# A change to a kernel

A Trainium2 kernel in Tile. Each change is traced through the code before it is run; then its result is given, and at the end why.

## The inputs

From the reference program:

~~~python
kernel_name = 'mk_adj_resnorm_d2_adj_1024_38a92d'
def setup_inputs(seed: int = 0):
    np.random.seed(seed)
    _w = jnp.asarray
    def _rec_inputs():
        import jax
        import jax.numpy as jnp
        _gk = jax.random.key(seed)
        x = -0.0003929 + 0.9999 * jax.random.normal(jax.random.fold_in(_gk, 1), (32, 512, 1024), jnp.float32)
        _w = (1.0 + jnp.arange(512, dtype=jnp.float32)) ** -0.5
        _w = _w / _w.mean()
        _pij = jnp.clip(0.0625 * _w[:, None] * _w[None, :], 0.0, 1.0)
        _a = jax.random.uniform(jax.random.fold_in(_gk, 2), (512, 512)) < _pij
        _a = jnp.logical_or(_a, jnp.swapaxes(_a, -1, -2))
        _a = jnp.logical_or(_a, jnp.eye(512, dtype=bool))
        _af = _a.astype(jnp.float32)
        _af = _af * jax.random.uniform(jax.random.fold_in(_gk, 3), (512, 512), jnp.float32, 0.05, 0.198159)
        adj = _af
        return x, adj
    x, adj = _rec_inputs()
    def _L0_gnn_setup():
        import jax, jax.numpy as jnp
        import numpy as np
        NEG_SLOPE = 0.01
        key = jax.random.key(seed)
        k1, k2, k3, k4, k5 = jax.random.split(key, 5)
        B, C, N, O = (32, 512, 1024, 512)
        x = jax.random.normal(k1, (B, C, N), dtype=jnp.float32)
        wq = jax.random.normal(k2, (C,), dtype=jnp.float32) * (1.0 / np.sqrt(C))
        wk = jax.random.normal(k3, (C,), dtype=jnp.float32) * (1.0 / np.sqrt(C))
        wm = jax.random.normal(k4, (O, C), dtype=jnp.float32) * (1.0 / np.sqrt(C))
        bm = jax.random.normal(k5, (O,), dtype=jnp.float32) * 0.01
        return {'x': x, 'wq': wq, 'wk': wk, 'wm': wm, 'bm': bm}
    _L0_gnn_all = _L0_gnn_setup()
    _L0_gnn_in = {k: v for k, v in _L0_gnn_all.items() if k in ('wq', 'wk', 'bm', )}
    del _L0_gnn_all
    def _L1_gnn_setup():
        import jax, jax.numpy as jnp
        import numpy as np
        DIM = 199
        K_HOP = 3
        def _khop_support(n, k):
            A = np.eye(n, dtype=np.float64)
            idx = np.arange(n)
            A[idx, (idx + 1) % n] = 1.0
            A[(idx + 1) % n, idx] = 1.0
            S = np.linalg.matrix_power(A, k)
            return (S > 0).astype(np.float32)
        key = jax.random.key(seed)
        kx, kk = jax.random.split(key)
        batch, n, f = (256, DIM, 1024)
        x = jax.random.normal(kx, (batch, n, f), dtype=jnp.float32)
        support = jnp.asarray(_khop_support(n, K_HOP))
        limit = float(np.sqrt(6.0 / (n + n)))
        kernel = jax.random.uniform(kk, (n, n), minval=-limit, maxval=limit, dtype=jnp.float32)
        bias = jnp.zeros((f,), dtype=jnp.float32)
        return {'x': x, 'support': support, 'kernel': kernel, 'bias': bias}
    _L1_gnn_all = _L1_gnn_setup()
    _L1_gnn_in = {k: v for k, v in _L1_gnn_all.items() if k in ('bias', )}
    del _L1_gnn_all
    return {
        "x": x,
        "adj": adj,
        "L0_gnn_wq": _L0_gnn_in["wq"],
        "L0_gnn_wk": _L0_gnn_in["wk"],
        "L0_gnn_bm": _L0_gnn_in["bm"],
        "L1_gnn_bias": _L1_gnn_in["bias"],
    }
~~~

## The kernel

This version passes the check below. Parts that the changes do not touch are left out, as marked.

~~~python
from contextlib import ExitStack
import concourse.bass as bass
import concourse.tile as tile
from concourse import mybir
from concourse.masks import make_identity
from concourse._compat import with_exitstack
F32 = mybir.dt.float32
BF16 = mybir.dt.bfloat16
I8 = mybir.dt.int8
U32 = mybir.dt.uint32
AF = mybir.ActivationFunctionType
ALU = mybir.AluOpType
AX = mybir.AxisListType
NEG_SLOPE = 0.01
EPS = 1e-5
# ... lines 16 to 28 left out
):
    nc = tc.nc
    P = 128
    B, C, N = x.shape
    CT = C // P
    NT = N // P
    H = 512
# ... lines 36 to 41 stand in the diff
    NB = N // R + 1
    LAST = N - (NB - 1) * R
# ... lines 44 to 55 stand in the diff
    mhalf = const.tile([P, 1], F32, name="mhalf")
    nc.vector.memset(mhalf, -0.5)
    adj_sb = const.tile([P, CT, C], F32, name="adj_sb")
    nc.sync.dma_start(out=adj_sb, in_=adj.rearrange("(r p) c -> p r c", p=P))
    xall = const.tile([P, 3, CT, N], F32, name="x")
    yall = const.tile([P, CT, N], F32, name="y")
    vall = const.tile([P, CT, N], F32, name="v")
    vec = vall[0 : 3 * CT, CT - 1, 0:P]
    for i, a in enumerate((wq, wk, bm)):
        nc.scalar.dma_start(
# ... lines 66 to 72 stand in the diff
        p0 = half * G
        nc.gpsimd.affine_select(
            out=tri[p0 : p0 + G, 0, :], in_=tri[p0 : p0 + G, 0, :], pattern=[[-2, G]],
            compare_op=ALU.is_ge, fill=0.0, base=half * RH, channel_multiplier=1,
        )
# ... lines 78 to 82 left out
    for row, i in ((0, 0), (G, 1)):
# ... lines 84 to 91 left out
    nc.vector.tensor_scalar(nel, el, -1.0, None, ALU.mult)
    first = const.tile([P, 2 * N - P], BF16, name="first")
    nc.vector.memset(first, TINY)
    nc.gpsimd.affine_select(
        out=first, in_=first, pattern=[[-1, 2 * N - P]], compare_op=ALU.is_ge,
# ... lines 97 to 103 stand in the diff
    for row in (0, G):
        nc.vector.memset(zs[row : row + 1, :, C + 1 : ZW], 0.0)
    xs, vs = {}, {}
    for b in range(B):
        xs[b] = xall[:, b % 3]
        vs[b] = vall if b < B - 2 else xall[:, (b - 1) % 3]
    def load(b, ct):
        nc.sync.dma_start(out=xs[b][:, ct, :], in_=x[b, ct * P : (ct + 1) * P, :])
# ... lines 112 to 160 stand in the diff
        nc.vector.tensor_tensor(a21, a11, a21, ALU.subtract)
    quarters = {
        "A11": a11, "A12": a12, "A22": a22,
        "S1": ws[:, 0], "S2": ws[:, 1], "S3": a21, "S4": ws[:, 2],
    }
    lq = const.tile([P, 2 * NB * G], F32, name="lq")
    lw = lq.rearrange("p (k g) -> p k g", g=G)
    rows = const.tile([P, NT, 3 * ZW], F32, name="rows")
    info = {}
    ranks = {}
    due = {}
    us = {}
    ops = {}
    zps = {}
    tabs = {}
    tds = {}
# ... lines 177 to 218 stand in the diff
        nc.vector.tensor_reduce(qmax, mx[:, 0:P], AX.X, ALU.max)
        nc.vector.tensor_scalar(bw, nel, qmax, None, ALU.mult)
        if to == "v":
            qs = vall[:, b, :]
            nc.scalar.copy(qs, qb)
            qb = qs
# ... lines 225 to 227 left out
        td = tdb[b % 2]
        rank = single.tile([P, NT], F32, name=f"rank_{b}", tag="rank")
        ranki = single.tile([P, NT], U32, name=f"ranki_{b}", tag="ranki")
        sgn = single.tile([P, NT], F32, name=f"sgn_{b}", tag="sgn")
        ranks[b] = (rank, ranki)
        tds[b] = td
# ... lines 234 to 245 stand in the diff
            )
        if turned is None:
            turned = some
        if not turned:
            return
        n0, n1 = turned[0], turned[-1] + 1
        nc.vector.tensor_scalar(ranki[:, n0:n1], rank[:, n0:n1], 3.0, None, ALU.mult)
    def send(b, nt):
        td, ranki = tds[b], ranks[b][1]
        sc = nc.gpsimd.indirect_dma_start(
            out=td[:, :],
            out_offset=bass.IndirectOffsetOnAxis(ap=ranki[:, nt : nt + 1], axis=0),
            in_=zrow[:, nt, :],
            in_offset=None,
            bounds_check=3 * N - 3,
            oob_is_err=False,
        )
        tc.declare_no_dep(sc.ins, group=f"sc_{b}", reason="ranks are distinct")
# ... lines 264 to 270 stand in the diff
    def share(b):
        qs, kc, sgn, qmax = info[b]
        half = single.tile([P, NT], U32, name=f"half_{b}", tag="half")
        nc.vector.tensor_scalar(half, sgn, -0.25, 0.25 * N - 0.25, ALU.mult, ALU.add)
        idx = single.tile([P, NT], U32, name=f"idx_{b}", tag="idx")
        nc.vector.tensor_scalar(idx, half, 2.0, None, ALU.mult)
        t = single.tile([P, 2, NT], F32, name=f"tk_{b}", tag="tk")
        nc.vector.tensor_scalar(t[:, 0, :], kc, qmax, 0.0, ALU.add, ALU.min)
        nc.vector.tensor_scalar(t[:, 1, :], kc, qmax, 0.0, ALU.add, ALU.max)
        tl = single.tile([P, NT], F32, name=f"tl_{b}", tag="tl")
        nc.vector.scalar_tensor_tensor(tl, t[:, 0, :], NEG_SLOPE, t[:, 1, :], ALU.mult, ALU.add)
        ac = single.tile([P, NT, 3], F32, name=f"ac_{b}", tag="ac")
        nc.scalar.activation(ac[:, :, 1], t[:, 0, :], AF.Exp, scale=1.0 - NEG_SLOPE)
        nc.scalar.activation(ac[:, :, 2], t[:, 1, :], AF.Exp, scale=NEG_SLOPE - 1.0)
        info[b] = (idx, ac, kc, tl)
    def fetch(b):
        zd = tds[b].rearrange("(s u) c -> s u c", u=3)
        full = zd[0 : (NB - 1) * R, 0, :].rearrange("(j q p) c -> q p j c", q=2, p=RH)
        for half in range(2):
# ... lines 290 to 301 stand in the diff
        bw = bws[b]
        if part == 0:
            w = single.tile([P, 2, NB], F32, name=f"w_{b}", tag="w")
            tabs[b] = w
        w = tabs[b]
        some = ((NB - 2, NB), (0, 2)) if part == 0 else ((0, NB - 2), (2, NB))
        for i, (j0, j1) in enumerate(some):
            nc.scalar.activation(
                w[:, i, j0:j1], zs[:, j0:j1, 0], AF.Exp,
                bias=bw[:, i : i + 1], scale=el[:, i : i + 1],
            )
        for i, (j0, j1) in enumerate(some):
            if part == 1:
                j0, j1 = max(j0, 1), min(j1, NB - 1)
            k = j0 - 1 if i == 0 else NB - 1 + j0
            by.tensor_tensor(
                lw[:, k : k + j1 - j0],
                tri[:, i, :].unsqueeze(1).to_broadcast([P, j1 - j0, G]),
                w[:, i, j0:j1].unsqueeze(2).to_broadcast([P, j1 - j0, G]),
                ALU.mult,
            )
        if part == 1:
            ends = w.rearrange("p i j -> p (i j)")[:, 0 : 2 * NB : 2 * NB - 1]
# ... lines 325 to 353 stand in the diff
        nc.gpsimd.indirect_dma_start(
            out=rows[:, mt, :],
            out_offset=None,
            in_=tds[b].rearrange("(s u) c -> s (u c)", u=3),
            in_offset=bass.IndirectOffsetOnAxis(ap=idx[:, mt : mt + 1], axis=0),
            bounds_check=N,
            oob_is_err=False,
        )
    def own(b, k0=0, k1=NT):
        idx, ac, kc, tl = info[b]
# ... lines 364 to 374 left out
    def norm(b, k0=0, k1=NT):
        idx, ac, kc, tl = info[b]
# ... lines 377 to 385 left out
    def shares(b, k0=0, k1=NT):
        own(b, k0, k1)
        norm(b, k0, k1)
    def scale(b, some):
        g, ra = mixes[b]
        for k in some:
            u = g[:, k, 1, 1 : C + 1]
            nc.scalar.activation(u, u, AF.Copy, scale=ra[:, k, 1:2])
    def gain(b, some):
        g, ra = mixes[b]
        for i in (2, 0):
            for k in some:
                u = g[:, k, 1, 1 : C + 1]
                nc.vector.scalar_tensor_tensor(
                    u, g[:, k, i, 1 : C + 1], ra[:, k, i : i + 1], u, ALU.mult, ALU.add
                )
        for k in some:
            us.setdefault(b, []).append(g[:, k, 1, 1 : C + 1])
    def stats(key, t):
        who = "_".join(str(i) for i in key)
        st = small.tile([P, NH, 6], F32, name=f"st_{who}", tag="st")
        for h in range(NH):
            nc.vector.bn_stats(st[:, h, :], t[:, h * H : (h + 1) * H])
        mv = small.tile([P, 2], F32, name=f"mv_{who}", tag="mv")
        nc.vector.bn_aggr(mv, st)
        due[key] = [t, mv]
    def root(*key):
        mv = due[key][1]
        rs = small.tile([P, 1], F32, name="rs_" + "_".join(str(i) for i in key), tag="rs")
        nc.gpsimd.tensor_scalar(rs, mv[:, 1:2], EPS, None, ALU.add)
        nc.gpsimd.tensor_tensor(rs, rs, mhalf, ALU.pow)
        due[key].append(rs)
    def shift(*key):
        t, mv, rs = due[key]
        nb = small.tile([P, 1], F32, name="nb_" + "_".join(str(i) for i in key), tag="nb")
        nc.vector.scalar_tensor_tensor(nb, mv[:, 0:1], -1.0, rs, ALU.mult, ALU.mult)
        due[key].append(nb)
    def apply(*key, by=None):
        t, mv, rs, nb = due.pop(key)
        if by is None:
# ... lines 426 to 452 stand in the diff
        "T3": y1[:, :, hi], "T4": y1[:, :, lo],
    }
    def part(b, name):
        if name in parts:
# ... lines 457 to 462 left out
    def sums(b, *some):
        for name in some:
            of, less = {
                "T1": ("Y12", "Y11"), "T2": ("Y22", "T1"), "T3": ("Y22", "Y12"), "T4": ("Y21", "T2"),
            }[name]
            nc.vector.tensor_tensor(part(b, name), part(b, of), part(b, less), ALU.subtract)
# ... lines 469 to 477 stand in the diff
                    part(b, y)[:, a, :], start=first and a == 0, stop=a == CT // 2 - 1,
                    skip_group_check=not first,
# ... lines 480 to 494 stand in the diff
        what = {
            "p1": ("A", "u", lo, False), "p5": ("B", "v", hi, False), "u2": ("A", "u", hi, False),
# ... lines 497 to 503 stand in the diff
    def roots(b, *some):
        for mt in some:
            root(1, b, mt)
    def ready(b, *some):
        for mt in some:
            shift(1, b, mt)
        for mt in some:
            apply(1, b, mt)
# ... lines 512 to 525 stand in the diff
            elif i % 2:
                read(names[i // 2])
            if i == 2:
                sums(b, "T3")
# ... lines 530 to 532 left out
    def last(b):
        parted = {}
        def half(mt, h):
            if mt not in parted:
                parted[mt] = small.tile([P, NH, 6], F32, name=f"st_1_{b}_{mt}", tag="st")
            nc.vector.bn_stats(parted[mt][:, h, :], vs[b][:, mt, h * H : (h + 1) * H])
        def whole(mt):
            half(mt, 0)
            mv = small.tile([P, 2], F32, name=f"mv_1_{b}_{mt}", tag="mv")
            nc.vector.bn_aggr(mv, parted[mt])
            due[1, b, mt] = [vs[b][:, mt], mv]
            root(1, b, mt)
        def done(mt):
            shift(1, b, mt)
            t, mv, rs, nb = due.pop((1, b, mt))
            nc.scalar.activation(t[:, lo], t[:, lo], AF.Identity, bias=nb, scale=rs)
            nc.vector.tensor_scalar(t[:, hi], t[:, hi], rs, nb, ALU.mult, ALU.add)
            for some in (lo, hi):
                nc.sync.dma_start(out=out[b, mt * P : (mt + 1) * P, some], in_=t[:, some])
        def after(i):
# ... lines 553 to 562 left out
            if i in (12, 13):
                whole(i - 10)
            if i == 12:
                ready(b, 0, 1)
        rest(b, after)
# ... lines 568 to 707 stand in the diff
        weigh(1, 1)
        gain(0, (0, 1))
        table(1, 2)
        gain(0, (2, 3))
        table(1, 3)
        peak(2)
        shares(0, NT // 2, NT)
        scale(0, range(NT // 2, NT))
# ... lines 716 to 793 stand in the diff
        s, mid, old = B - 2, B - 1, B - 3
        weigh(mid, 0, by=nc.gpsimd)
        for mt in range(NT // 2, NT):
            pick(s, mt)
        stats1(old, 0, 1)
        table(mid, 0, by=nc.vector)
        roots(old, 0, 1)
        table(mid, 1, by=nc.vector)
        weigh(mid, 1)
        table(mid, 2, by=nc.vector)
        stats1(old, 2)
        ready(old, 0)
        table(mid, 3, by=nc.vector)
# ... lines 807 to 809 left out
        table(mid, 4, by=nc.vector)
# ... lines 811 to 814 left out
        table(mid, 5)
        ready(old, 3)
        share(mid)
        gain(s, (4, 5))
        scale(s, (6, 7))
# ... lines 820 to 836 stand in the diff
            if i in (3, 9):
                k = (i - 3) * 2 // 3
                shares(mid, k, k + NT // 2)
                scale(mid, range(k, k + NT // 2))
            if i in (5, 7):
                gain(mid, (i - 5, i - 4))
            if i == 9:
# ... lines 844 to 855 stand in the diff
        opening()
        for s in range(1, B - 2):
            slot(s)
        end()
# ... lines 860 to 873 left out
    for i, (shape, dtype) in enumerate(_OUTS):
# ... lines 875 to 881 left out
~~~

## The check

Each version is built for the chip and then run in the instruction-level simulator with its race detector on. The run must end, and the outputs must be finite and agree with the reference within bounds. A version can fail by a data race, a semaphore race, a deadlock, NaN or inf, wrong values, a read of memory that it has not written, or a refusal by the build. The simulator fills memory that was never written with NaN and refuses most reads of bytes that still belong to an earlier tile. Tile gives a tile its slot at its first write; tiles of one tag take their slots in the order in which the code first writes them, while other ready work may be reordered; a deadlock over slots is found when the kernel is built.

## Change 1, to the kernel above

~~~diff
--- before.py
+++ after.py
@@ -36,6 +36,8 @@
     NH = N // H
     CE = C // 2 + 1
     ZW = C + 2
+    ZB = ZW + 1
+    SC = 32.0
     G = P // 2
     RH = 60
     R = 2 * RH
@@ -44,12 +46,10 @@
     TL = 48
     NS = 2 * ((NB - 1) * RH + TL)
     const = ctx.enter_context(tc.tile_pool(name="const", bufs=1))
-    tpool = ctx.enter_context(tc.tile_pool(name="tpool", bufs=3))
-    junk = ctx.enter_context(tc.tile_pool(name="junk", bufs=1))
+    tpool = ctx.enter_context(tc.tile_pool(name="tpool", bufs=2))
     small = ctx.enter_context(tc.tile_pool(name="small", bufs=3))
     single = ctx.enter_context(tc.tile_pool(name="single", bufs=1))
-    ps_mm = ctx.enter_context(tc.tile_pool(name="ps_mm", bufs=3, space=bass.MemoryType.PSUM))
-    ps_t = ctx.enter_context(tc.tile_pool(name="ps_t", bufs=1, space=bass.MemoryType.PSUM))
+    ps = ctx.enter_context(tc.tile_pool(name="ps", bufs=1, space=bass.MemoryType.PSUM))
     dram = ctx.enter_context(tc.tile_pool(name="dram", bufs=1, space=bass.MemoryType.DRAM))
     ident = const.tile([P, P], F32, name="ident")
     make_identity(nc, ident)
@@ -66,7 +66,10 @@
             out=vec[i * CT : (i + 1) * CT, :], in_=a.rearrange("(t p) -> t p", p=P)
         )
     nbm = const.tile([P, CT], F32, name="nbm")
-    bias_bc = const.tile([P, N], F32, name="bias_bc")
+    seeds = const.tile([P, 2, H], BF16, name="seeds")
+    nc.vector.memset(seeds, 0.0)
+    ones = const.tile([P, 1], BF16, name="ones")
+    nc.vector.memset(ones, 1.0)
     tri = const.tile([P, 2, G], F32, name="tri")
     nc.vector.memset(tri, 1.0)
     for half in range(2):
@@ -97,7 +100,7 @@
         fill=0.0, base=N - P - 1, channel_multiplier=1,
     )
     zrow = const.tile([P, NT, ZW], F32, name="zrow")
-    zs = const.tile([P, NB, ZW], F32, name="zs")
+    zs = const.tile([P, NB, ZB], F32, name="zs")
     nc.vector.memset(zs, 0.0)
     nc.vector.memset(zs[:, :, 0:1], FAR)
     nc.vector.memset(zs[:, :, C + 1 : ZW], 1.0)
@@ -112,49 +115,64 @@
     for b in range(3):
         for ct in range(CT):
             load(b, ct)
-        if b == 0:
-            nc.sync.dma_start(out=bias_bc, in_=bias.partition_broadcast(P))
+        if b == 1:
+            nc.sync.dma_start(out=yall[:, 0], in_=bias.partition_broadcast(P))
     tdb = [dram.tile([3 * NS, ZW], F32, name=f"td{i}", tag=f"td{i}") for i in range(2)]
     for td in tdb:
         nc.sync.dma_start(
-            out=td.rearrange("(s u) c -> s u c", u=3)[N:NS, 0, :], in_=zs[P + N - NS : P, 0, :]
+            out=td.rearrange("(s u) c -> s u c", u=3)[N:NS, 0, :], in_=zs[P + N - NS : P, 0, 0:ZW]
         )
         odd = td.rearrange("(s w u) c -> s w (u c)", w=2, u=3)
         for r in range(0, NS // 2, P):
             n = min(P, NS // 2 - r)
             nc.sync.dma_start(
-                out=odd[r : r + n, 1, ZW : 3 * ZW],
-                in_=zs[0:n, 0:2, :].rearrange("p j c -> p (j c)"),
+                out=odd[r : r + n, 1, ZW : 3 * ZW].rearrange("p (j c) -> p j c", j=2),
+                in_=zs[0:n, 0:2, 0:ZW],
             )
-    wmT = const.tile([P, CT, ZW], F32, name="wmT")
+    wb = const.tile([P, 7, CT // 2, CE], F32, name="wb")
     w1 = adj_sb
+    left, right = slice(0, CE), slice(CE, ZW)
+    def bank(tag, shape, name):
+        return ps.tile(shape, F32, name=name, tag=tag)
     def turn_weights():
-        pt = ps_t.tile([P, N], F32, name="pt_v", tag="t")
+        pt = bank("T", [P, N], "pt_v")
         nc.tensor.transpose(pt[:, 0 : 3 * CT], vec, ident[0 : 3 * CT, 0 : 3 * CT])
-        nc.vector.tensor_copy(wmT[:, :, 0], pt[:, 0:CT])
-        nc.vector.tensor_copy(wmT[:, :, C + 1], pt[:, CT : 2 * CT])
+        for i in range(2):
+            nc.vector.tensor_copy(wb[:, 2 * i + 1, :, 0], pt[:, 2 * i : 2 * i + 2])
+            nc.vector.tensor_copy(wb[:, 2 * i, :, CE - 1], pt[:, CT + 2 * i : CT + 2 * i + 2])
         nc.vector.tensor_scalar(nbm, pt[:, 2 * CT : 3 * CT], -1.0, None, ALU.mult)
-        for ct in range(CT):
-            pt = ps_mm.tile([P, C], F32, name=f"pt_{ct}", tag="mm")
+        for ct in (2, 3, 0, 1):
+            pt = bank("ABCT"[ct], [P, C], f"pt_{ct}")
             for ot in range(CT):
                 nc.tensor.transpose(
                     pt[:, ot * P : (ot + 1) * P], adj_sb[:, ot, ct * P : (ct + 1) * P], ident
                 )
-            if ct % 2:
-                nc.scalar.copy(wmT[:, ct, 1 : C + 1], pt)
-            else:
-                nc.vector.tensor_copy(wmT[:, ct, 1 : C + 1], pt)
+            i = 2 * (ct // 2)
+            nc.vector.tensor_copy(wb[:, i, ct % 2, 0 : CE - 1], pt[:, C // 2 : C])
+            nc.scalar.copy(wb[:, i + 1, ct % 2, 1:CE], pt[:, 0 : C // 2])
+        for to, of, less in ((4, 1, 0), (5, 3, 4), (6, 2, 5), (1, 3, 1)):
+            nc.vector.tensor_tensor(wb[:, to], wb[:, of], wb[:, less], ALU.subtract)
+    def seed_bias():
+        part = yall[:, 1, 0:H].bitcast(BF16)
+        b0 = yall[:, 0]
+        nc.vector.tensor_tensor(b0[:, H:N], b0[:, H:N], b0[:, 0:H], ALU.subtract)
+        for i, row in enumerate((0, 32, 64)):
+            nc.vector.tensor_copy(part, b0)
+            nc.vector.tensor_copy(
+                seeds[row : row + 1].rearrange("p h c -> p (h c)"), part[row : row + 1]
+            )
+            if i < 2:
+                nc.vector.tensor_tensor(b0, b0, part, ALU.subtract)
     lo, hi = slice(0, H), slice(H, N)
     C2 = C // 2
     ws = const.tile([P, 3, CT // 2, C2], F32, name="ws")
     a11, a12 = w1[:, 0 : CT // 2, 0:C2], w1[:, CT // 2 : CT, 0:C2]
     a21, a22 = w1[:, 0 : CT // 2, C2:C], w1[:, CT // 2 : CT, C2:C]
     def square_weights():
-        nc.vector.tensor_tensor(w1, adj_sb, adj_sb, ALU.mult)
+        nc.vector.scalar_tensor_tensor(w1, adj_sb, SC, adj_sb, ALU.mult, ALU.mult)
         for ct in range(CT):
-            nc.vector.tensor_tensor(
-                w1[:, ct, ct * P : (ct + 1) * P], w1[:, ct, ct * P : (ct + 1) * P], ident, ALU.add
-            )
+            w = w1[:, ct, ct * P : (ct + 1) * P]
+            nc.vector.scalar_tensor_tensor(w, ident, SC, w, ALU.mult, ALU.add)
         nc.vector.tensor_tensor(ws[:, 0], a21, a22, ALU.add)
         nc.vector.tensor_tensor(ws[:, 1], ws[:, 0], a11, ALU.subtract)
         nc.vector.tensor_tensor(ws[:, 2], a12, ws[:, 1], ALU.subtract)
@@ -177,42 +195,82 @@
     mixes = {}
     bws = {}
     qbs = {}
+    junks = {}
     tops = {}
-    def keep(b, nt):
-        nc.scalar.copy(
-            zrow[:, nt, :].rearrange("p (h c) -> p h c", h=2), zps.pop((b, nt))[:, :, 0:CE]
-        )
-    def project(b, nt, part, kept=True):
+    halves = {
+        "P1": ("A11", 0, "A"), "P2": ("A12", 2, "C"), "P3": ("S4", 3, "B"), "P4": ("A22", 6, "A"),
+        "P5": ("S1", 4, "B"), "P6": ("S2", 5, "A"), "P7": ("S3", 1, "A"),
+    }
+    order = [
+        (g, f"P{p}", i)
+        for g, p in (
+            (0, 2), (0, 1), (0, 5), (0, 6), (0, 3), (0, 7), (1, 2), (0, 4),
+            (1, 5), (1, 1), (1, 3), (1, 6), (1, 7), (1, 4),
+        )
+        for i in range(2)
+    ]
+    NP = len(order)
+    Q = 2 * P
+    def side(b, g, name):
         xb = xs[b]
-        if part == 0:
-            zps[b, nt] = ps_mm.tile([P, 2, H], F32, name=f"zp_{b}_{nt}", tag="mm")
-        zp = zps[b, nt]
-        for ct in range(part * CT // 2, (part + 1) * CT // 2):
-            for h in range(2):
+        if name[0] == "A":
+            c, n = (int(i) - 1 for i in name[1:])
+            n, c = c, n
+            return xb[:, 2 * c : 2 * c + 2, n * H + g * Q : n * H + (g + 1) * Q]
+        i = int(name[1]) - 1
+        if g == 1 and b > 2:
+            return rows[:, i, :].rearrange("p (u c) -> p u c", u=3)[:, 0:3:2, 0:Q]
+        of = vall if g == 1 else yall
+        return of[:, 2:4, i * Q : (i + 1) * Q]
+    def mix(b, g, *some, by=nc.vector):
+        for i in some:
+            of, op, more = {
+                1: ("A21", ALU.add, "A22"), 2: ("S1", ALU.subtract, "A11"),
+                3: ("A11", ALU.subtract, "A21"), 4: ("A12", ALU.subtract, "S2"),
+            }[i]
+            by.tensor_tensor(side(b, g, f"S{i}"), side(b, g, of), side(b, g, more), op)
+    def project(b, i, j=None):
+        for g, name, m in order[i : i + 1 if j is None else j]:
+            a, w, at = halves[name]
+            first = name in ("P1", "P2", "P5")
+            if first and m == 0:
+                zps[g, at] = bank(at, [P, 2, H], f"zp_{at}_{b}_{g}")
+            for c in range(2):
                 nc.tensor.matmul(
-                    zp[:, h, 0:CE],
-                    xb[:, ct, nt * P : (nt + 1) * P],
-                    wmT[:, ct, h * CE : (h + 1) * CE],
-                    start=(ct == 0),
-                    stop=(ct == CT - 1),
+                    zps[g, at][:, m, 0:CE],
+                    side(b, g, a)[:, c, m * P : (m + 1) * P],
+                    wb[:, w, c, :],
+                    start=first and c == 0,
+                    stop=c == 1,
+                    skip_group_check=not first,
                 )
-        if part == 1 and kept:
-            keep(b, nt)
+    def keep(b, g, *some):
+        for what in some:
+            at, half, n, seen = {
+                "p1": ("A", right, 0, False), "p5": ("B", left, 4, False),
+                "u2": ("A", left, 0, False), "11": ("C", right, 0, True),
+                "12": ("B", left, 0, True), "22": ("A", left, 4, True), "21": ("A", right, 4, False),
+            }[what]
+            to = zrow[:, n + 2 * g : n + 2 * g + 2, half]
+            of = zps[g, at][:, :, 0:CE]
+            if seen:
+                nc.vector.tensor_tensor(to, of, to, ALU.add)
+            else:
+                nc.scalar.copy(to, of)
     def peak(b):
         tops[b] = small.tile([P, 1], F32, name=f"q8_{b}", tag="q8")
         nc.vector.tensor_reduce(tops[b], zrow[:, :, 0], AX.X, ALU.max)
-        kc = small.tile([P, NT], F32, name=f"kc_{b}", tag="kc")
-        nc.vector.tensor_copy(kc, zrow[:, :, C + 1])
+        info[b] = small.tile([P, NT], F32, name=f"kc_{b}", tag="kc")
+    def ends(b):
+        nc.vector.tensor_copy(info[b][1], zrow[:, :, C + 1])
         nc.vector.memset(zrow[:, :, C + 1], 1.0)
-        info[b] = kc
     def spread(b, to="lq"):
-        pool, tag = (ps_mm, "mm") if to == "v" else (ps_t, "t")
-        qb = pool.tile([P, N], F32, name=f"qb_{b}", tag=tag)
+        qb = bank("B", [P, N], f"qb_{b}")
         for nt in range(NT):
             nc.tensor.transpose(
                 qb[:, nt * P : (nt + 1) * P], zrow[:, nt, 0:1].to_broadcast([P, P]), ident
             )
-        mx = ps_mm.tile([P, N], F32, name=f"mx_{b}", tag="mm")
+        mx = bank("C", [P, N], f"mx_{b}")
         nc.tensor.transpose(mx[:, 0:P], tops.pop(b).to_broadcast([P, P]), ident)
         qmax = small.tile([P, 1], F32, name=f"qmax_{b}", tag="qmax")
         bw = small.tile([P, 2], F32, name=f"bw_{b}", tag="bw")
@@ -234,12 +292,14 @@
         bws[b] = bw
         info[b] = (qs, info[b], sgn, qmax)
         qbs[b] = qb
+        junk = yall[:, 1] if b < 2 else tpool.tile([P, ZW], F32, name=f"junk_{b}", tag="ts")
+        junks[b] = junk.bitcast(I8)
     def place(b, *some, turned=None):
         rank, ranki = ranks[b]
         qs = qbs[b]
         for nt in some:
             o = N - P - nt * P
-            lt = junk.tile([P, N], I8, name=f"lt_{b}_{nt}", tag="lt")
+            lt = junks[b][:, 0:N]
             nc.vector.scalar_tensor_tensor(
                 lt, qs, zrow[:, nt, 0:1], first[:, o : o + N],
                 ALU.subtract, ALU.is_lt, accum_out=rank[:, nt : nt + 1],
@@ -264,7 +324,7 @@
         tc.add_to_no_dep_group(f"sc_{b}", sc.ins)
     def count(b, nt):
         qs, kc, sgn, qmax = info[b]
-        sg = junk.tile([P, N], I8, name=f"sg_{b}_{nt}", tag="sg")
+        sg = junks[b][:, N : 2 * N]
         nc.scalar.activation(
             sg, qs, AF.Sign, bias=kc[:, nt : nt + 1], accum_out=sgn[:, nt : nt + 1]
         )
@@ -290,12 +350,12 @@
             r = (NB - 1) * R + half * RH
             n = min(RH, N - r)
             nc.sync.dma_start(
-                out=zs[half * G + 1 : half * G + 1 + n, NB - 1, :], in_=zd[r : r + n, 0, :]
+                out=zs[half * G + 1 : half * G + 1 + n, NB - 1, 0:ZW], in_=zd[r : r + n, 0, :]
             )
         for j0, j1 in ((0, 2), (NB - 2, NB - 1), (2, NB - 2)):
             for half in range(2):
                 nc.sync.dma_start(
-                    out=zs[half * G + 1 : half * G + 1 + RH, j0:j1, :],
+                    out=zs[half * G + 1 : half * G + 1 + RH, j0:j1, 0:ZW],
                     in_=full[half, :, j0:j1, :],
                 )
     def weigh(b, part, by=nc.vector):
@@ -325,29 +385,35 @@
             nc.vector.tensor_tensor(
                 lw[:, 2 * NB - 2 :], tri, ends.unsqueeze(2).to_broadcast([P, 2, G]), ALU.mult
             )
-    def table(b, step, by=nc.gpsimd, pool=ps_t):
+    def table(b, step, by=nc.gpsimd, on=None):
         td = tds[b].rearrange("(s w u) c -> s w u c", w=2, u=3)
-        tp = pool.tile([P, 2, H], F32, name=f"tp_{b}_{step}", tag="t" if pool is ps_t else "mm")
+        tp = bank("T", [P, 2, H], f"tp_{b}_{step}")
         js = (NB - 1 - step, step)
         ks = (js[0] - 1 if js[0] else 2 * NB - 2, 2 * NB - 1 if js[1] == NB - 1 else NB - 1 + js[1])
         for h in range(2):
             for i, j in enumerate(js):
                 nc.tensor.matmul(
                     tp[i * G : (i + 1) * G, h, 0:CE], lw[:, ks[i], :],
-                    zs[:, j, h * CE : (h + 1) * CE], start=True, stop=True,
+                    zs[:, j, 1 + h * CE : 1 + (h + 1) * CE], start=True, stop=True,
                 )
-        ts = tpool.tile([P, ZW], F32, name=f"ts_{b}_{step}", tag="ts")
+        if step < NB // 2:
+            ts = tpool.tile([P, ZW], F32, name=f"ts_{b}_{step}", tag="ts")
+        else:
+            ts = zs[:, NB - 1 - step if step < NB - 1 else NB // 2 + 1, 1:ZB]
         nc.scalar.copy(ts.rearrange("p (h c) -> p h c", h=2), tp[:, :, 0:CE])
         for i, j in enumerate(js):
             to = j - 1 + 2 * i
             if 0 <= to < NB and i == 0:
-                by.tensor_copy(zs[0:1, to, 1:ZW], ts[0:1, 1:ZW])
+                by.tensor_copy(zs[0:1, to, 1:ZW], ts[0:1, 0 : ZW - 1])
+            elif 0 <= to < NB and on is not None:
+                on.tensor_copy(zs[G : G + 1, to, 1:ZW], ts[G : G + 1, 0 : ZW - 1])
             elif 0 <= to < NB:
-                nc.scalar.copy(zs[G : G + 1, to, 1:ZW], ts[G : G + 1, 1:ZW])
+                nc.scalar.copy(zs[G : G + 1, to, 1:ZW], ts[G : G + 1, 0 : ZW - 1])
         for i, j in enumerate(js):
             n = RH if j < NB - 1 else TL
             nc.sync.dma_start(
-                out=td[j * RH : j * RH + n, 0, 1 + i, :], in_=ts[i * G + 1 : i * G + 1 + n, :]
+                out=td[j * RH : j * RH + n, 0, 1 + i, 1:ZW],
+                in_=ts[i * G + 1 : i * G + 1 + n, 0 : ZW - 1],
             )
     def pick(b, mt):
         idx = info[b][0]
@@ -426,27 +492,36 @@
             nc.scalar.activation(t, t, AF.Identity, bias=nb, scale=rs)
         else:
             by.tensor_scalar(t, t, rs, nb, ALU.mult, ALU.add)
-    def turn(b, ot, pool=ps_mm):
+    def turn(b, ot, at="C"):
         ub = us[b]
-        op = pool.tile([P, N], F32, name=f"op_{b}_{ot}", tag="mm" if pool is ps_mm else "t")
+        op = bank(at, [P, N], f"op_{b}_{ot}")
         for mt in range(NT):
             nc.tensor.transpose(
                 op[:, mt * P : (mt + 1) * P], ub[mt][:, ot * P : (ot + 1) * P], ident
             )
         tops[b, ot] = op
     def add(b, ot):
+        sm = small.tile([P, 1], F32, name=f"sm_{b}_{ot}", tag="sm")
         nc.vector.scalar_tensor_tensor(
-            yall[:, ot], tops.pop((b, ot)), nbm[:, ot : ot + 1], xs[b][:, ot], ALU.max, ALU.add
-        )
+            yall[:, ot], tops.pop((b, ot)), nbm[:, ot : ot + 1], xs[b][:, ot], ALU.max, ALU.add,
+            accum_out=sm,
+        )
+        due[0, b, ot] = sm
     def settle(b, ot):
-        if ot > 0:
-            shift(0, b, ot - 1)
-        stats((0, b, ot), yall[:, ot])
-        if ot > 0:
-            apply(0, b, ot - 1)
-    def join(b, ot):
-        add(b, ot)
-        settle(b, ot)
+        sm = due[0, b, ot]
+        nm, sq, r = (
+            small.tile([P, 1], F32, name=f"{i}_{b}_{ot}", tag=i) for i in ("nm", "sq", "r")
+        )
+        nc.scalar.activation(nm, sm, AF.Copy, scale=-1.0 / N)
+        nc.scalar.activation(xs[b][:, ot], yall[:, ot], AF.Square, bias=nm, accum_out=sq)
+        nc.gpsimd.tensor_scalar(r, sq, N * EPS, None, ALU.add)
+        nc.gpsimd.tensor_tensor(r, r, mhalf, ALU.pow)
+        due[0, b, ot] = nm, r
+    def finish(b, ot):
+        nm, r = due.pop((0, b, ot))
+        nb = small.tile([P, 1], F32, name=f"nb_{b}_{ot}", tag="nb0")
+        nc.scalar.activation(nb, nm, AF.Copy, scale=r)
+        nc.scalar.activation(yall[:, ot], yall[:, ot], AF.Identity, bias=nb, scale=r)
     y1, y2 = yall[:, 0 : CT // 2], yall[:, CT // 2 : CT]
     parts = {
         "Y11": y1[:, :, lo], "Y12": y1[:, :, hi], "Y21": y2[:, :, lo], "Y22": y2[:, :, hi],
@@ -469,9 +544,14 @@
     def layer1(b):
         v = vs[b]
         row = {"u": slice(0, CT // 2), "v": slice(CT // 2, CT)}
-        def make(w, y, at, first, m, some=range(CT // 2)):
-            if 0 in some and first and m == 0:
-                ops[b, at] = ps_mm.tile([P, 2, H], F32, name=f"o{at}_{b}", tag="mm")
+        def seed(at):
+            o = ops[b, at] = bank(at, [P, 2, H], f"o{at}_{b}")
+            for m in range(2):
+                nc.tensor.matmul(o[:, m, :], ones.to_broadcast([P, P]), seeds[:, "AB".index(at), :], start=True, stop=True)
+        def make(w, y, at, m, some=range(CT // 2)):
+            first = at == "C"
+            if first and m == 0:
+                ops[b, at] = bank(at, [P, 2, H], f"o{at}_{b}")
             for a in some:
                 nc.tensor.matmul(
                     ops[b, at][:, m, :], quarters[w][:, a, m * P : (m + 1) * P],
@@ -480,15 +560,16 @@
                 )
         def read(at, of, half, seen, m=None):
             to, o = v[:, row[of], half], ops[b, at]
-            more = to if seen else bias_bc[:, half].unsqueeze(1).to_broadcast([P, 2, H])
             if m is not None:
-                to, o, more = to[:, m, :], o[:, m, :], more[:, m, :]
-            nc.vector.tensor_tensor(to, o, more, ALU.add)
+                to, o = to[:, m, :], o[:, m, :]
+            if seen:
+                nc.vector.tensor_tensor(to, o, to, ALU.add)
+            else:
+                nc.scalar.copy(to, o)
         mul = []
         for of in (
-            ("A11", "Y11", "A", True), ("S1", "T1", "B", True), ("S2", "T2", "A", False),
-            ("S4", "Y22", "B", False), ("S3", "T3", "A", False), ("A12", "Y21", "C", True),
-            ("A22", "T4", "A", False),
+            ("A11", "Y11", "A"), ("S1", "T1", "B"), ("S2", "T2", "A"), ("A12", "Y21", "C"),
+            ("S3", "T3", "A"), ("S4", "Y22", "B"), ("A22", "T4", "A"),
         ):
             for m in range(2):
                 mul.append(lambda *some, of=(*of, m): make(*of, *some))
@@ -497,7 +578,7 @@
             "12": ("B", "u", hi, True), "22": ("A", "v", hi, True), "11": ("C", "u", lo, True),
             "21": ("A", "v", lo, False),
         }
-        return mul, lambda name, m=None: read(*what[name], m)
+        return seed, mul, lambda name, m=None: read(*what[name], m)
     def stats1(b, *some):
         for mt in some:
             stats((1, b, mt), vs[b][:, mt])
@@ -512,14 +593,16 @@
             store(b, mt)
     def store(b, mt):
         nc.sync.dma_start(out=out[b, mt * P : (mt + 1) * P, :], in_=vs[b][:, mt])
-    names = ("p1", "p5", "u2", "12", "22", "11", "21")
+    names = ("p1", "p5", "u2", "11", "22", "12", "21")
     def rest(b, after):
-        mul, read = layer1(b)
+        seed, mul, read = layer1(b)
+        seed("A")
         for i in range(len(mul)):
+            if i == 2:
+                seed("B")
             mul[i]()
             if i == 0:
-                shift(0, b, CT - 1)
-                apply(0, b, CT - 1)
+                finish(b, CT - 1)
                 sums(b, "T2")
             if b == B - 1 and i > 5:
                 read(names[i // 2], i % 2)
@@ -568,140 +651,150 @@
         done(2)
         done(3)
     def phase(s, mid, new, old):
-        mul, read = layer1(s)
+        seed, mul, read = layer1(s)
+        more = new + 1 < B
         def rank(*some):
             for nt in some:
                 place(new, nt, turned=(nt - 1, nt) if nt % 2 else ())
+                if nt == 0:
+                    ends(new)
                 count(new, nt)
-        mul[0]((0,))
-        table(mid, NB - 1, pool=ps_mm)
-        shift(0, s, CT - 1)
-        apply(0, s, CT - 1)
-        for mt in (2, 3):
-            if old is not None:
-                apply(1, old, mt)
-                store(old, mt)
-        mul[0]((1,))
+        finish(s, CT - 1)
+        seed("A")
+        table(mid, NB - 1)
+        mul[0]()
         mul[1]()
         pick(mid, 0)
         pick(mid, 1)
         rank(0)
+        read("p1")
+        seed("B")
         mul[2]()
         mul[3]()
-        sums(s, "T2")
-        read("p1")
         rank(1)
         send(new, 0)
         send(new, 1)
         pick(mid, 2)
         pick(mid, 3)
+        sums(s, "T2")
+        rank(2)
+        read("p5")
         mul[4]()
         mul[5]()
-        rank(2)
-        read("p5")
         rank(3)
         send(new, 2)
         send(new, 3)
         if new < B - 1:
             pick(mid, 4)
+        sums(s, "T4")
+        read("u2")
         mul[6]()
         mul[7]()
+        rank(4)
         sums(s, "T3")
-        rank(4)
-        read("u2")
-        mul[8]()
-        mul[9]()
         rank(5)
         send(new, 4)
         send(new, 5)
         if new < B - 1:
             pick(mid, 5)
+        read("11")
+        mul[8]()
+        mul[9]()
         rank(6)
         rank(7)
         send(new, 6)
         send(new, 7)
-        sums(s, "T4")
         if new < B - 1:
             pick(mid, 6)
             pick(mid, 7)
         fetch(new)
+        if more:
+            mix(new + 1, 0, 1, 2)
+        read("22")
         mul[10]()
         mul[11]()
-        read("22")
+        shares(mid, 0, NT // 2)
+        scale(mid, range(NT // 2))
+        read("12")
         mul[12]()
         mul[13]()
-        read("12")
-        read("11")
-        shares(mid, 0, NT // 2)
-        scale(mid, range(NT // 2))
+        if more:
+            mix(new + 1, 0, 4, 3)
+        gain(mid, (0, 1))
         read("21")
-        gain(mid, (0, 1))
         gain(mid, (2, 3))
+    kept = {
+        3: (0, "p1", "11"), 5: (0, "p5"), 7: (0, "u2"), 9: (0, "12"), 11: (0, "22"), 15: (0, "21"),
+        17: (1, "p5"), 19: (1, "p1", "11"), 21: (1, "12"), 23: (1, "u2"), 25: (1, "22"), 27: (1, "21"),
+    }
+    kept[21], kept[23] = (), (1, "u2", "12")
+    def whole(b, before={}, after={}):
+        mix(b, 0, 1, 2, 4, 3)
+        mix(b, 1, 1, 2, 4, 3)
+        for i in range(NP):
+            for f in before.get(i, ()):
+                f()
+            project(b, i)
+            if kept.get(i):
+                keep(b, *kept[i])
+            for f in after.get(i, ()):
+                f()
     def begin():
         turn_weights()
-        for z in range(NT):
-            project(0, z, 0)
-            project(0, z, 1)
+        whole(0)
         square_weights()
         peak(0)
         spread(0, "v")
+        ends(0)
         for some in ((0,), (1, 2), (3, 4), (5, 6), (7,)):
             place(0, *some)
             for nt in some:
                 send(0, nt)
         fetch(0)
-        for z in range(NT):
-            if z == NT - 2:
-                weigh(0, 0)
-            if z == NT - 1:
-                table(0, 0)
-            project(1, z, 0)
-            if z == NT - 1:
-                table(0, 1)
-                weigh(0, 1)
-            project(1, z, 1)
-            if z < NT - 2:
-                count(0, z)
+        seed_bias()
+        whole(
+            1,
+            before={
+                21: (lambda: weigh(0, 0),),
+                24: (lambda: table(0, 0),),
+                26: (lambda: table(0, 1), lambda: weigh(0, 1)),
+            },
+            after={
+                i: (lambda z=z: count(0, z),) for z, i in enumerate((3, 7, 10, 14, 17, 21))
+            },
+        )
         peak(1)
         spread(1, "v")
-        for z in range(NT):
-            step = 2 * z + 2
-            if 2 * z < NT:
-                place(1, 2 * z, 2 * z + 1)
-            if step < NB:
-                table(0, step)
-            if z == NT - 1:
-                table(1, 0)
-            if z > 0:
-                keep(2, z - 1)
-            if z == 0:
-                count(0, NT - 2)
-            if z == 1:
-                share(0)
-            project(2, z, 0)
-            if z < NT // 2:
-                send(1, 2 * z)
-            if step + 1 < NB:
-                table(0, step + 1)
-            if z == NT - 1:
-                table(1, 1)
-            if z == 0:
-                count(0, NT - 1)
-            project(2, z, 1, kept=False)
-            if z < NT // 2:
-                send(1, 2 * z + 1)
-            if z == NT // 2 - 1:
-                for mt in range(NT // 2):
-                    pick(0, mt)
-                fetch(1)
-                for mt in range(NT // 2, NT):
-                    pick(0, mt)
-            if z == NT - 2:
-                weigh(1, 0)
-            if z >= NT // 2 - 1:
-                for nt in range(2 * z - 6, min(2 * z - 4, NT)):
-                    count(1, nt)
-        keep(2, NT - 1)
+        ends(1)
+        def pair(nt):
+            place(1, nt, nt + 1)
+            send(1, nt)
+            send(1, nt + 1)
+        def gather():
+            for mt in range(NT // 2):
+                pick(0, mt)
+            fetch(1)
+            for mt in range(NT // 2, NT):
+                pick(0, mt)
+        whole(
+            2,
+            before={
+                0: (lambda: pair(0), lambda: table(0, 2), lambda: count(0, 6)),
+                2: (lambda: pair(4), lambda: table(0, 3), lambda: count(0, 7)),
+                4: (lambda: pair(2), lambda: table(0, 4), lambda: share(0)),
+                5: (lambda: pair(6), lambda: table(0, 5)),
+                7: (lambda: table(0, 6),),
+                9: (lambda: table(0, 7),),
+                11: (lambda: table(0, 8),),
+                12: (gather,),
+                13: (lambda: count(1, 0), lambda: count(1, 1)),
+                16: (lambda: count(1, 2), lambda: count(1, 3)),
+                19: (lambda: count(1, 4), lambda: count(1, 5)),
+                23: (lambda: count(1, 6), lambda: count(1, 7), lambda: weigh(1, 0)),
+                25: (lambda: table(1, 0),),
+                27: (lambda: table(1, 1),),
+            },
+        )
     def opening():
         shares(0, 0, NT // 2)
         scale(0, range(NT // 2))
@@ -716,78 +809,91 @@
         gain(0, range(NT // 2, NT))
         share(1)
         for ot in range(CT):
-            turn(0, ot)
+            turn(0, ot, "CA"[ot % 2])
+            table(1, 4 + ot)
+            add(0, ot)
+            settle(0, ot)
+            if ot > 0:
+                finish(0, ot - 1)
             if ot == CT - 1:
                 sums(0, "T1")
-            table(1, 4 + ot, pool=ps_t if ot < CT - 1 else ps_mm)
-            join(0, ot)
-            root(0, 0, ot)
             load(3, ot)
         spread(2)
         phase(0, 1, 2, None)
     def slot(s):
         new, mid, old = s + 2, s + 1, s - 1
-        tz = NT // 2
-        for z in range(NT):
-            step, ot = 2 * (z - tz), z - tz
-            if z == NT - 1:
-                turn(s, CT - 1)
-                sums(s, "T1")
-            project(new, z, 0)
-            if step >= 0:
-                table(mid, step)
-            if ot == 0:
-                roots(old, 0, 1)
-            if ot == 1:
-                root(0, s, 0)
-            if ot == 2:
-                roots(old, 2, 3)
-            if z == NT - 1:
-                add(s, CT - 1)
-            if 0 < ot < CT - 1:
-                turn(s, ot)
-            if z == NT - 1:
-                shift(0, s, CT - 2)
-                apply(0, s, CT - 2)
-            project(new, z, 1)
-            if z == 0:
-                shares(s, NT // 2, NT)
-                scale(s, (4, 5))
-                stats1(old, 0)
-                gain(s, (4, 5))
-            if z == 1:
-                weigh(mid, 0)
-                scale(s, (6, 7))
-                gain(s, (6, 7))
-            if z == 3:
-                stats1(old, 1)
-            if step == 0:
-                weigh(mid, 1)
-            if step >= 0:
-                table(mid, step + 1, pool=ps_mm if z == NT - 1 else ps_t)
-            if ot == 0:
-                turn(s, ot)
-            if step == 4:
-                share(mid)
-            if 0 <= ot < CT - 1:
-                join(s, ot)
-                if ot > 0:
-                    root(0, s, ot)
-            if ot == 0:
-                for mt in (0, 1):
-                    shift(1, old, mt)
-                    apply(1, old, mt, by=nc.vector)
-                    store(old, mt)
-            if ot == 1:
-                stats1(old, 2, 3)
-            if ot == 2:
-                for mt in (2, 3):
-                    shift(1, old, mt)
-            if new + 1 < B and z >= tz:
+        def step(i, j=None):
+            for i in range(i, i + 1 if j is None else j):
+                project(new, i)
+                if kept.get(i):
+                    keep(new, *kept[i])
+        step(0, 2)
+        stats1(old, 0)
+        step(2, 4)
+        shares(s, NT // 2, NT)
+        scale(s, (4, 5))
+        step(4, 6)
+        stats1(old, 1)
+        roots(old, 0, 1)
+        scale(s, (6, 7))
+        mix(new, 1, 1, 2)
+        step(6, 8)
+        gain(s, (4, 5))
+        step(8, 10)
+        mix(new, 1, 4, 3)
+        gain(s, (6, 7))
+        step(10, 12)
+        stats1(old, 2)
+        weigh(mid, 0)
+        step(12, 16)
+        stats1(old, 3)
+        roots(old, 2, 3)
+        weigh(mid, 1)
+        step(16, 18)
+        table(mid, 0)
+        step(18, 20)
+        for mt in (0, 1):
+            shift(1, old, mt)
+            apply(1, old, mt, by=nc.vector)
+            store(old, mt)
+        table(mid, 1)
+        step(20, 22)
+        table(mid, 2)
+        share(mid)
+        step(22, 24)
+        table(mid, 3)
+        for mt in (2, 3):
+            shift(1, old, mt)
+            apply(1, old, mt, by=nc.vector)
+            store(old, mt)
+        turn(s, 0)
+        add(s, 0)
+        settle(s, 0)
+        step(24)
+        table(mid, 4)
+        turn(s, 1)
+        add(s, 1)
+        settle(s, 1)
+        finish(s, 0)
+        step(25)
+        table(mid, 5)
+        turn(s, 2)
+        add(s, 2)
+        settle(s, 2)
+        finish(s, 1)
+        step(26)
+        table(mid, 6)
+        peak(new)
+        step(27)
+        turn(s, 3)
+        add(s, 3)
+        settle(s, 3)
+        finish(s, 2)
+        sums(s, "T1")
+        table(mid, 7)
+        if new + 1 < B:
+            for ot in range(CT):
                 load(new + 1, ot)
-        peak(new)
-        stats((0, s, CT - 1), yall[:, CT - 1])
-        root(0, s, CT - 1)
         spread(new)
         phase(s, mid, new, old)
     def end():
@@ -820,17 +926,19 @@
         table(mid, 6)
         gain(s, (6, 7))
         table(mid, 7)
-        turn(s, 0)
-        turn(s, 1)
+        turn(s, 0, "A")
+        turn(s, 1, "B")
         table(mid, NB - 1)
-        turn(s, 2)
-        turn(s, 3)
+        turn(s, 2, "C")
+        turn(s, 3, "A")
         some = {1: (0, 1), 2: (2, 3, 4), 3: (5, 6, 7)}
         for ot in range(CT):
+            add(s, ot)
+            settle(s, ot)
+            if ot > 0:
+                finish(s, ot - 1)
             if ot == CT - 1:
                 sums(s, "T1")
-            join(s, ot)
-            root(0, s, ot)
             for mt in some.get(ot, ()):
                 pick(mid, mt)
         def after(i):
@@ -844,12 +952,14 @@
                 gain(mid, range(NT // 2, NT))
         rest(s, after)
         for ot in range(CT):
-            turn(mid, ot, pool=ps_mm if ot else ps_t)
+            turn(mid, ot, "TCBA"[ot])
         for ot in range(CT):
+            add(mid, ot)
+            settle(mid, ot)
+            if ot > 0:
+                finish(mid, ot - 1)
             if ot == CT - 1:
                 sums(mid, "T1")
-            join(mid, ot)
-            root(0, mid, ot)
         last(mid)
     with tc.manual_schedule():
         begin()
~~~

### Trace

1. The hunks in order.
- Constants: `ZB = ZW + 1` = 515, `SC = 32.0`.
- Pools: `tpool` goes 3→2, `junk` is removed, and one PSUM pool `ps` with `bufs=1` replaces `ps_mm`/`ps_t`.
- `bias_bc` is replaced by `seeds` and `ones`. `zs` widens to 515 columns.
- Bias now lands in `yall[:, 0]`; the DRAM initialisation slices `0:ZW`.
- `wmT` becomes `wb` (seven blocks). `seed_bias` is new. `square_weights` scales by 32.
- Projection becomes 28 products; `keep`, `peak`, `ends` and `spread` change; `qb` takes tag B and `mx` tag C.
- Junk lives in `yall[:, 1]` or tag `ts`.
- `fetch` slices `0:ZW` and `table` shifts by a column; late tables write into `zs`.
- `turn`, `add`, `settle`, `finish` change.
- Layer 1 gets bias seeds and a new product order.
- `phase`, `begin`, `slot`, `end` are rescheduled.

2. PSUM space. Tags A, B, C, T each hold at most `[P, 2, H]` fp32 = 4096 bytes = two banks. Four tags make eight banks, all of PSUM, with one slot each. Space fits, but each new tile of a tag must wait until its predecessor's last reader.

3. SBUF space, large tiles padded to 32 bytes: x 49152, y and v 32768, adj 8192, ws 6144, lq 4608, rows 49344, zrow 16448, zs 18560, wb 14400, first 3840, seeds 2048, ident and tri 1024, tpool 2·2080 = 4160. That is 210688. Visible `small` tags give 448·3 = 1344, visible `single` tags 448, small constants about 160: 212640 against about 212,800. The tags inside `own` and `norm` are left out, so fewer than 200 bytes remain for them. The change adds about 544 bytes net. This stays open.

4. Is the projection algebra right? `wb[0]` is the right column half and `wb[1]` the left. With those swapped, `(4,1,0)` gives T1, `(5,3,4)` gives T2, `(6,2,5)` gives −T4, and `(1,3,1)` gives T3. P1 = A11·wb0 and P2 = A12·wb2 make "11", the right half of the first rows. A holds P1, then +P6 = U2, +P7, −P4; B holds P5, +P3. "12" adds U2 already in `zrow`; "22" adds P5. All match Winograd's form.

5. Bank turnover in `project`. Product 12 reopens C after `kept[3]` read it; 16 reopens B after `kept[9]`; 18 reopens A after `kept[15]`. `kept[23]` reads u2 and 12, before 24 adds P7. `start` is set only on P1, P2, P5 with c == 0, and m = 0 and 1 lie in different banks. No group clears another's bits.

6. Layer 1. A is seeded with bias_lo, B with bias_hi − bias_lo, through rows 0, 32, 64 of `seeds` against `ones`; other rows are zero. u2 carries bias_lo, "12" adds B and reaches bias_hi, "22" adds p5 and reaches bias_hi, "21" keeps bias_lo, "11" adds p1. Scaling by 32 is removed by the later normalisation, and the bias input is zeros. Values hold.

7. Late tables in `zs`. NB = 1024//120 + 1 = 9. Step 4 reads block 4 twice and writes block 4. Step 5 reads 3 and 5 and writes 3, which step 3 already used. Step 7 writes 1; step 8 reads 0 and 8 and writes 5, finished at step 5. Column 0 survives since writes start at 1. Column 514 starts at zero and stays a sum of zeros. Pad rows 61–63 now keep table values, finite, beside a column 0 of FAR; the FAR value and `tri` lines are left out. No overwrite of live data appears.

8. DRAM coverage. The old store wrote `td[..., 0, 1 + i, :]`; the new one writes `1:ZW`. The initialisation of the `u` = 1, 2 rows covers only `odd[r : r + n, 1, ...]`, the odd s. So column 0 of u = 1 and 2 at even s has no printed writer. `pick` gathers `(u c)`, all 1542 values, at `idx = half * 2`, an even s. Never-written bytes therefore reach `rows[:, mt, ZW]` and `[..., 2*ZW]`. `gain` reads only `1 : C + 1`. The bytes are unwritten in any case, a genuine fault candidate at run time.

9. Junk on tag `ts`. Each batch first-writes junk and then ts0..ts3; steps 4 to 8 take no slot. With two slots, the batch's tables wait for the counts, which come earlier. This rotation is sound.

10. Who holds bank B in `phase`? `spread` makes `qb = bank("B", ...)`, then `qbs[b] = qb`, and `place` reads `qs = qbs[b]`. Only under `to == "v"` does the printed code set `qb = qs` to move it to SBUF. `phase` follows `spread(new)` with the default "lq". Lines 225–227 are left out; the printed lines keep `qs` in `info` and `qb` in `qbs` as separate objects, needed only where they differ. The old code also kept this `qb` on the lone `ps_t` slot and sent `table(mid, NB - 1, pool=ps_mm)` elsewhere. On the printed lines `place` reads PSUM B for all eight nt.

11. Run phase(0, 1, 2, None). PE: `seed("A")`, table 8, mul 0 and 1, then `seed("B")` first-writes the next B tile. Its slot frees only after `place(2, 7)`. PE holds mul 2 to 7 behind it, including A12·Y21 into C.

12. VectorE: rank(0) to rank(5) with the sums, then `read("11")`, where `nc.vector.tensor_tensor(to, o, to, ALU.add)` needs C from mul 6 and 7. rank(6) and rank(7) follow it in the code. The Trainium skill's PSUM page says the VectorE queue is strict FIFO and matmuls run in program order. `read("11")` waits for PE, PE waits for B, B waits for rank(7) behind `read("11")`. The loop closes under `tc.manual_schedule()` if that keeps the written order.

13. Could the rest of `phase` break it? ScalarE's `read("p5")` also waits for mul 2 and 3, and the `count` calls after it on that queue stall too. Nothing ahead of `seed("B")` releases B. Every steady slot has the same order.

14. Weighing. The slot cycle on tag B is met first, at build, and holds in every batch unless the omitted lines rebind `qb`. Next comes the unwritten column 0 in `td`, at run time, then the narrow SBUF margin. The forecast is a deadlock over the B slot.

Verdict before the run: it deadlocks (chance of passing: 27 in 100).

### Result

The version deadlocked.

~~~text
DeadlockException: Deadlock detected!
Tile oB_0_1042 (needed by I-1043, InstMatmult from kernel.py::550) is waiting for a slot of tag 'B' of pool 'ps' (bufs=1); all of that tag's slots are held by qb_2_993.
If the tiles on a line above must be live at the same time, raise bufs= for their tag or give some of them another tag.
  line 987, in kernel: with _tile.TileContext(nc) as tc:
~~~

## Trying a fix

Steps 10 and 11 found this: oB_0_1042 waits for tag B, which qb_2_993 holds until place ends. Reading spread's qs, likely an SBUF copy, frees B early. Two further changes: step 8's unwritten column, and last's half-1 statistics, taken once more in whole.

~~~diff
--- before.py
+++ after.py
@@ -126,8 +126,9 @@
         for r in range(0, NS // 2, P):
             n = min(P, NS // 2 - r)
-            nc.sync.dma_start(
-                out=odd[r : r + n, 1, ZW : 3 * ZW].rearrange("p (j c) -> p j c", j=2),
-                in_=zs[0:n, 0:2, 0:ZW],
-            )
+            for w in range(2):
+                nc.sync.dma_start(
+                    out=odd[r : r + n, w, ZW : 3 * ZW].rearrange("p (j c) -> p j c", j=2),
+                    in_=zs[0:n, 0:2, 0:ZW],
+                )
     wb = const.tile([P, 7, CT // 2, CE], F32, name="wb")
     w1 = adj_sb
@@ -292,5 +293,5 @@
         bws[b] = bw
         info[b] = (qs, info[b], sgn, qmax)
-        qbs[b] = qb
+        qbs[b] = qs
         junk = yall[:, 1] if b < 2 else tpool.tile([P, ZW], F32, name=f"junk_{b}", tag="ts")
         junks[b] = junk.bitcast(I8)
@@ -622,4 +623,5 @@
         def whole(mt):
             half(mt, 0)
+            half(mt, 1)
             mv = small.tile([P, 2], F32, name=f"mv_1_{b}_{mt}", tag="mv")
             nc.vector.bn_aggr(mv, parted[mt])
~~~

The last reader of qb becomes the copy in spread, ahead of every product of phase, so seed("B") no longer waits for place. Column 0 of the even rows is written before any gather, and whole recomputes half 1 after "12" is added. No tile is added. The remaining risks are that left-out lines 225 to 227 bind qs to PSUM, the narrow SBUF margin, and a value fault hidden by the deadlock. A pass is more likely than not. Chance of passing: 66 in 100.

The patched version deadlocked.

~~~text
DeadlockException: Deadlock detected!
Tile mv_1_0_3_1282 (needed by I-1283, InstBNStatsAggregate from kernel.py::477) is waiting for a slot of tag 'mv' of pool 'small' (bufs=3); all of that tag's slots are held by mv_1_0_0_1192, mv_1_0_1_1222, mv_1_0_2_1262.
If the tiles on a line above must be live at the same time, raise bufs= for their tag or give some of them another tag.
  line 989, in kernel: with _tile.TileContext(nc) as tc:
~~~

### A second try, on top of the first

The run shows the first fault gone: the message names tag mv, not B, so another deadlock that the first hid now shows. In slot(1), stats1(old, ...) first-writes mv_1_0_0, mv_1_0_1 and mv_1_0_2, filling three slots. stats1(old, 3) then needs a fourth for mv_1_0_3, yet shift, which last reads mv, comes for mt 0 and 1 only after step(18, 20), behind the waiting bn_aggr on VectorE. The change's new slot order set this off. Tag rs has the same slip: roots(old, 2, 3) would make four before any apply. A repair can finish rows 0 and 1 before stats1(old, 3). Moving their loop there mends both tags, whereas more bufs would enlarge every small tag past the narrow SBUF margin.

~~~diff
--- before.py
+++ after.py
@@ -849,4 +849,8 @@
         weigh(mid, 0)
         step(12, 16)
+        for mt in (0, 1):
+            shift(1, old, mt)
+            apply(1, old, mt, by=nc.vector)
+            store(old, mt)
         stats1(old, 3)
         roots(old, 2, 3)
@@ -855,8 +859,4 @@
         table(mid, 0)
         step(18, 20)
-        for mt in (0, 1):
-            shift(1, old, mt)
-            apply(1, old, mt, by=nc.vector)
-            store(old, mt)
         table(mid, 1)
         step(20, 22)
~~~

At stats1(old, 3) only mv_1_0_2 is still live, and at roots(old, 2, 3) the first two rs tiles have been released by apply, so both tags stay within three slots in every slot call. Both roots precede the moved loop, so its inputs exist, and no tile is added. The other printed small tags keep at most three live. Left-out lines of end and last, and values not yet checked, remain the risk; a pass is somewhat more likely than not. Chance of passing: 64 in 100.

The patched version passed the check.

The run confirms that both slot deadlocks are gone; the patched version was not run on a chip. The patch cures them, relying on the left-out binding of `qs`. `place` now waits for that copy, and `stats1(old, 3)` for the moved loop. The `w` loop and second `half` call were not tested alone. The second try's "more bufs would enlarge every small tag past the narrow SBUF margin" holds for `bufs` of the whole pool, where a fourth slot adds 448 bytes against the fewer than 200 of step 3. The message speaks of `bufs=` for a tag, and a fourth slot for `mv` and `rs` alone adds 64 bytes, which must still fit beside the tags inside `own` and `norm`.

## Why change 1 failed

The rule is that a tag has `bufs` slots, one in `ps`, and that a tile holds its slot until its last access, read or write; a new first write must not wait on an access queued behind work that needs that write. The message states the held slots, and the Trainium skill's PSUM page gives the FIFO order. In `phase` before the change, `qb` had the `ps_t` slot to itself, and `table(mid, NB - 1, pool=ps_mm)` and the products used three other slots.

The second fault follows the same rule within VectorE: with three slots, a fourth `mv` needs the `shift` of one of the three to stand earlier in the queue. The old `slot` ran `stats1(old, 2, 3)` only after `shift` and `apply` of rows 0 and 1.

On a chip. The build stops while the instructions are being ordered, so no program exists and nothing reaches a chip.

The trace in hindsight. The forecast was right; steps 10 to 12 decided it.
Step 6, "removed by the later normalisation": `settle` forms r from `sq` plus `N * EPS`, so `yall` comes out smaller by sqrt(1024) = 32, and `SC` restores that.
Step 9, "Each batch": for `b < 2` junk is `yall[:, 1]`.
Step 14, "in every batch": batches 0 and 1 use `"v"`.
Missed: `slot` runs `stats1` and `roots` for all four `mt` before `shift(1, old, 0)`, so four `mv` and four `rs` tiles would be live on three slots; the second run met the `mv` case.
Step 8's unwritten column 0 was not run by itself; the patched version writes it. Step 3's margin sufficed: the patch adds no tile, and the patched version built. Step 10 left lines 225–227 open; the passing run fits a copy of `qb` in SBUF there.

To carry over. When a change merges tags, lowers `bufs`, or moves a first write or a last reader, in PSUM or SBUF, count the live tiles of each tag again. Where a first write finds all slots held, check that a last reader which frees one does not wait, directly or through the engines' queues, for that first write.
